# DLRM tower: embedding lookups, pairwise feature dot products, three-layer top MLP

A Trainium2 kernel in raw Bass, and a series of changes to it. Each change is traced through the code, then its result is given.

The batch of 2048 is handled as eight chunks of 256, in four pairs. Small tables are looked up by one-hot matmuls: the scalar engine splits each table into `table_hi` and shifts the ids, the vector engine makes `table_lo` and the one-hot parts, and the tensor engine sums into `oh_ps`. The other tables, and after the first pair the last small one, are gathered by gpsimd into six `rows` slots and transposed on the tensor engine, and the scalar engine copies both kinds into `feat`. Pairwise dot products go through `dot_ps`, `dots` (for the last chunk, spare space in `feat`) and a DRAM scratch into the layout that the MLP reads. Counted semaphores order every step between engines, and `ORDER` fixes the interleaving on the scalar and tensor engines.

## The inputs

The reference program's inputs, by name, type and shape:

~~~text
r_dense_features: float32 [2048, 128]
ids: int32 [2048, 26]
tbl_0: float32 [1000, 128]
tbl_1: float32 [1000, 128]
tbl_2: float32 [125000, 128]
tbl_3: float32 [1250, 128]
tbl_4: float32 [1000, 128]
tbl_5: float32 [12500, 128]
tbl_6: float32 [12500, 128]
tbl_7: float32 [12500, 128]
tbl_8: float32 [1000, 128]
tbl_9: float32 [1000, 128]
tbl_10: float32 [1000, 128]
tbl_11: float32 [12500, 128]
tbl_12: float32 [1000, 128]
tbl_13: float32 [1250, 128]
tbl_14: float32 [12500, 128]
tbl_15: float32 [12500, 128]
tbl_16: float32 [1000, 128]
tbl_17: float32 [1250, 128]
tbl_18: float32 [12500, 128]
tbl_19: float32 [1000, 128]
tbl_20: float32 [12500, 128]
tbl_21: float32 [1000, 128]
tbl_22: float32 [12500, 128]
tbl_23: float32 [1250, 128]
tbl_24: float32 [1000, 128]
tbl_25: float32 [1000, 128]
W_top1: float32 [607, 512]
b_top1: float32 [512]
W_top2: float32 [512, 256]
b_top2: float32 [256]
W_top3: float32 [256, 1]
~~~

## The kernel

This version passes the check below.

~~~python
import concourse.bass as bass
from concourse import mybir
from concourse.alu_op_type import AluOpType as ALU
from contextlib import ExitStack
import itertools
B, F, D = 2048, 26, 128
ROWS = [1000, 1000, 125000, 1250, 1000, 12500, 12500, 12500, 1000, 1000, 1000, 12500, 1000,
        1250, 12500, 12500, 1000, 1250, 12500, 1000, 12500, 1000, 12500, 1250, 1000, 1000]
N1, N2 = 512, 256
P = 128
NF = F + 1
SMALL = min(ROWS)
LOOKUPS = (12, 11, 11, 11)
NO = min(LOOKUPS)
ONEHOT = [f for f in range(F) if ROWS[f] == SMALL][:max(LOOKUPS)]
GATHERED = [f for f in range(F) if f not in ONEHOT]
CH = 256
TILES = CH // P
NCH = B // CH
BOTH = 2 * CH
NPAIR = NCH // 2
Q = 4
NI = NF
QS = CH // Q
PACK = 2
TILE = P // (Q // PACK)
ALONE = len(GATHERED) // 2
UNITS = 2 * ALONE + 1
UNIT = [GATHERED[2 * u:2 * u + 2] for u in range(ALONE)]
ODD = ONEHOT[NO]
RING = 6
RPP = 8
TP = SMALL // RPP
PARTS = 4
PROWS = RPP // PARTS
PLACES = 3
IDSLOTS = 6
RAWS = 8
GPU = 8
GUNITS = QS // GPU
NJ = NF - 1
PAIRS = NF * (NF - 1) // 2
DIST = NF // 2
ZC = -(-PAIRS // P)
ZR = PAIRS // ZC
ZI = ZR // DIST
LAYER2 = 4
FIRST = ("i0 s0 i1 s1 l0 c0 i2 s2 l1 c1 i3 s3 r0 l2 c2 i4 s4 r1 l3 c3 i5 s5 r2 l4 c4 s6 i6 r3 l5 c5 s7 i7 r4 "
         "l6 c6 s8 i8 r5 l7 c7 s9 i9 r6 f l8 c8 s10 i10 l9 c9 s11 i11 r8 l10 c10 r9 j0 l11 c11 e0 e1 e2 e3 r10 j1 "
         "e4 e5 g j2 e6 e7 r11 j3 j4 j5")
SECOND = ("l0 q12 l1 q13 q14 d0 d1 d2 d3 d4 d5 d6 c0 d7 c1 o0 r0 o1 o2 r1 o3 r2 o4 "
          "l2 c2 r3 i6 l3 c3 r4 i7 l4 c4 r5 i8 l5 c5 i9 l6 c6 r6 i10 l7 c7 r7 f l8 c8 r8 l9 c9 r9 l10 c10 r10 "
          "j0 m0 g m1 e0 e1 r11 e2 e3 e4 e5 e6 e7 r12 m2 j1 m3 r13 j2 j3 m4 r14 j4 j5")
LEAD = "l0 l1 r0 o0 o1 r1 d0 d1 d2 d3 d4 d5 d6 c0 d7 c1 r2 o2 r3 o3 o4 r4 "
THIRD = (LEAD + "l2 c2 l3 c3 r5 i6 l4 c4 r6 i7 l5 c5 i8 r7 f l6 c6 i9 l7 c7 r8 i10 l8 c8 r9 l9 c9 l10 c10 r10 "
         "j0 m0 g m1 r11 e0 e1 e2 e3 r12 e4 e5 e6 e7 r13 m2 j1 m3 r14 j2 j3 m4 j4 j5")
LAST = (LEAD + "l2 c2 l3 c3 r5 i6 l4 c4 r6 i7 l5 c5 i8 r7 f l6 c6 i9 l7 c7 r8 i10 l8 c8 r9 l9 c9 r10 g l10 c10 r11 "
        "m0 m1 r12 e0 e1 e2 e3 r13 e4 e5 e6 e7 r14")
TAIL = "k2 d0 d1 d2 d3 d4 d5 d6 d7 k3 k4 o0 o1 o2 o3 o4 m0 m1 m2 m3 m4"
ORDER = [FIRST, SECOND, THIRD, LAST, TAIL]
WEIGHT_DMAS = ZC + 6
DMA = 16
def steps(order):
    return [(step[0], int(step[1:] or 0)) for step in order.split()]
def looked(j):
    return sum(LOOKUPS[:j])
def unit_no(j, u):
    return UNITS * j - (j > 0) + u - (j == 0 and u > ALONE)
def pair(row):
    i, d = divmod(row, DIST)
    if i == NF - 1:
        return NJ - DIST + d, NF - 1
    i, j = divmod(i * (NJ + 1) + d + 1, NJ)
    return min(i, j), max(i, j)
assert sorted(pair(row) for row in range(PAIRS)) == [(a, b) for a in range(NF) for b in range(a + 1, NF)]
Z_DMAS = ZC + 2
def dlrm_tower(nc, dense_t, dense_f, idx, ids_t, tables, w1, b1, w2, b2, w3, y):
    fp32, fp32r, i32, i16 = mybir.dt.float32, mybir.dt.float32r, mybir.dt.int32, mybir.dt.int16
    ACT = mybir.ActivationFunctionType
    dots_dram = nc.dram_tensor("dots_scratch", (2, NI * (NJ + 1), CH), fp32, kind="Internal").ap()
    ctx = ExitStack()
    with ctx:
        def sb(name, shape, dt):
            return ctx.enter_context(nc.sbuf_tensor(name, shape, dt))
        def ps(name, shape, dt):
            return ctx.enter_context(nc.psum_tensor(name, shape, dt))
        def sem(name):
            return ctx.enter_context(nc.semaphore(name))
        feat = sb("feat", [P, 2, CH, NF], fp32)
        table_hi = sb("table_hi", [P, NO + 1, RPP * D], fp32r)
        table_lo = sb("table_lo", [P, NO + 1, RPP * D], fp32r)
        onehot = sb("onehot", [P, PLACES, PROWS, BOTH], fp32r)
        ids_bc = sb("ids_bc", [P, IDSLOTS, BOTH], i16)
        rows = sb("rows", [P, RING, 2, TILES, D], fp32)
        dense_sb = sb("dense_sb", [P, CH], fp32)
        idx_sb = sb("idx_sb", [P, 2, UNITS * 2 * TILES], i32)
        dots = sb("dots", [P, PACK * NJ * QS], fp32)
        zt = sb("zt", [P, ZC + 1, CH], fp32)
        w1_sb = sb("w1_sb", [P, ZC + 1, N1], fp32)
        w2_sb = sb("w2_sb", [P, N1 // P, N2], fp32)
        w3_sb = sb("w3_sb", [P, N2], fp32)
        b1_sb = sb("b1_sb", [P, N1 // P], fp32)
        b2_sb = sb("b2_sb", [P, N2], fp32)
        h1 = sb("h1", [P, N1 // P, CH], fp32)
        h2 = sb("h2", [P, TILES, N2], fp32)
        y_sb = sb("y_sb", [P, B // P], fp32)
        row_i = sb("row_i", [P, 1], i32)
        row_f = sb("row_f", [P, 1], fp32)
        ident = sb("ident", [P, P], fp32)
        diag = h1[:, 2, 0:P].bitcast(i32)
        w1_dense2 = h1[:, 0:2, :].rearrange("p a b -> p (a b)")
        def raw_table(u):
            slot = u % RAWS
            if slot < 3:
                return dots[:, slot * RPP * D:(slot + 1) * RPP * D]
            if slot == 3:
                return zt[:].rearrange("p c b -> p (c b)")
            if slot == 4:
                return h1[:].rearrange("p c b -> p (c b)")
            if slot == 7:
                return w2_sb[:].rearrange("p c n -> p (c n)")
            return w1_sb[:, 2 * (slot - 5):2 * (slot - 4), :].rearrange("p c n -> p (c n)")
        tr_ps = ps("tr_ps", [P, 2, 2, CH], fp32)
        oh_ps = ps("oh_ps", [P, 2, BOTH], fp32)
        dot_ps = ps("dot_ps", [P, 2, 512], fp32)
        mlp_ps = ps("mlp_ps", [P, 2, 512], fp32)
        idx_loaded = [sem(f"idx_loaded{p}") for p in range(2)]
        ids_loaded = [sem(f"ids_loaded{s}") for s in range(IDSLOTS)]
        rows_loaded = [sem(f"rows_loaded{s}") for s in range(RING)]
        dense_loaded = sem("dense_loaded")
        table_loaded = [sem(f"table_loaded{u}") for u in range(NO + 1)]
        dense_out = sem("dense_out")
        weights_loaded = sem("weights_loaded")
        iotas_made = sem("iotas_made")
        ids_shifted = sem("ids_shifted")
        row_f_made = sem("row_f_made")
        ident_made = sem("ident_made")
        hi_made = sem("hi_made")
        lo_made = sem("lo_made")
        w1_summed = sem("w1_summed")
        onehot_made = sem("onehot_made")
        onehot_read = sem("onehot_read")
        transposed = sem("transposed")
        transposed_out = sem("transposed_out")
        looked_up_out = sem("looked_up_out")
        dots_done = sem("dots_done")
        dots_out_act = sem("dots_out_act")
        dots_out_dve = sem("dots_out_dve")
        dots_stored = sem("dots_stored")
        z_loaded = [sem(f"z_loaded{p}") for p in range(2)]
        l1_done = sem("l1_done")
        h1_made = sem("h1_made")
        l2_done = sem("l2_done")
        h2_made = sem("h2_made")
        y_made = sem("y_made")
        y_stored = sem("y_stored")
        def onehot_part(m, part):
            return onehot[0:TP, (PARTS * m + part) % PLACES]
        def feat_view(par, fs):
            v = feat[:, par].rearrange("p b f -> p f b")
            return v[:, fs[0] + 1:fs[-1] + 2:max(fs[-1] - fs[0], 1)]
        def unit_view(u):
            if u == ALONE:
                return feat[:, :, :, ODD + 1]
            return feat_view(int(u > ALONE), UNIT[u % (ALONE + 1)])
        def spare(a, b):
            return feat[:, 0].rearrange("p b f -> p (b f)")[:, a:b]
        def z_of(n):
            if n >= NCH - 2:
                z = n - (NCH - 2)
                return spare(z * (ZC + 1) * CH, (z + 1) * (ZC + 1) * CH).rearrange("p (c b) -> p c b", b=CH)
            return zt[:]
        def dots_of(n):
            if n == NCH - 1:
                return spare(2 * (ZC + 1) * CH, 2 * (ZC + 1) * CH + PACK * NJ * QS)
            return dots[:]
        def dot_rows(t):
            return slice(TILE * t, TILE * t + PACK * NI)
        def dot_copy(n, v, t):
            dst = dots_of(n)[dot_rows(t)].rearrange("p (x g) -> p x g", g=QS)[:, :, v * GPU:(v + 1) * GPU]
            src = dot_ps[dot_rows(t), v % 2, 0:GPU * PACK * NJ].rearrange("p (g x) -> p x g", g=GPU)
            return dst, src
        block = ctx.enter_context(nc.Block())
        @block.sync
        def _(sp):
            def load_idx(j):
                if j >= 2:
                    sp.wait_ge(transposed, unit_no(j - 1, 0))
                sp.dma_start(idx_sb[:, j % 2, :], idx[j]).then_inc(idx_loaded[j % 2], DMA)
            def load_ids(m):
                if m >= IDSLOTS:
                    sp.wait_ge(onehot_made, PARTS * (m - IDSLOTS + 1))
                sp.dma_start(ids_bc[:, m % IDSLOTS, :], ids_t[m:m + 1, :].broadcast_to([P, BOTH])
                             ).then_inc(ids_loaded[m % IDSLOTS], DMA)
            def load_dense(n):
                if n:
                    sp.wait_ge(dense_out, n)
                sp.dma_start(dense_sb[:], dense_f[n]).then_inc(dense_loaded, DMA)
            def load_table(u):
                raw = raw_table(u)
                src = tables[ONEHOT[u]].rearrange("(r c) d -> r (c d)", c=RPP)
                if u >= RAWS:
                    sp.wait_ge(lo_made, u - RAWS + 1)
                if u == 4:
                    sp.wait_ge(ident_made, 1)
                sp.dma_start(raw[0:120], src[0:120]).then_inc(table_loaded[u], DMA)
                sp.dma_start(raw[120:TP], src[120:TP]).then_inc(table_loaded[u], DMA)
            def store_products(n):
                sp.wait_ge(dots_out_act, GUNITS * (n + 1))
                sp.wait_ge(dots_out_dve, GUNITS * (n + 1))
                products = dots_dram[n % 2, 0:NI * NJ, :].rearrange("(i j) b -> i j b", j=NJ)
                for q in range(Q):
                    row = TILE * (q // PACK) + NI * (q % PACK)
                    own = dots_of(n)[row:row + NI].rearrange("p (k j g) -> p k j g", k=PACK, j=NJ)
                    sp.dma_start(products[:, :, q * QS:(q + 1) * QS], own[:, q % PACK]).then_inc(dots_stored, DMA)
            def make_z(n):
                z = z_of(n)
                loaded = z_loaded[n % 2]
                if 0 < n < NCH - 2:
                    sp.wait_ge(l1_done, N1 // P * n)
                sp.dma_start(z[:, ZC, :], dense_t[n]).then_inc(loaded, DMA)
                sp.wait_ge(dots_stored, Q * DMA * (n + 1))
                for c in range(ZC):
                    i0, m = c * ZI, min(ZI, NF - 1 - c * ZI)
                    runs = dots_dram[n % 2, i0 * (NJ + 1) + 1:(i0 + m) * (NJ + 1) + 1, :]
                    sp.dma_start(z[0:m * DIST, c, :],
                                 runs.rearrange("(i d) b -> i d b", d=NJ + 1)[:, 0:DIST, :]
                                 ).then_inc(loaded, DMA)
                sp.dma_start(z[ZR - DIST:ZR, ZC - 1, :], dots_dram[n % 2, NI * NJ - DIST:NI * NJ, :]
                             ).then_inc(loaded, DMA)
            load_idx(0)
            for u in range(IDSLOTS):
                load_ids(u)
                load_table(u)
            for u in range(IDSLOTS, RAWS):
                load_table(u)
            load_dense(0)
            load_idx(1)
            for u in range(RAWS, NO + 1):
                load_table(u)
                load_ids(u - RAWS + IDSLOTS)
            for u in range(NO + 1 - RAWS + IDSLOTS, NO + 1):
                load_ids(u)
            load_dense(1)
            for u in range(3):
                load_ids(looked(1) + u)
            sp.wait_ge(lo_made, RAWS)
            for c in range(ZC):
                sp.dma_start(w1_sb[0:ZR, c, :], w1[D + c * ZR:D + (c + 1) * ZR, :]).then_inc(weights_loaded, DMA)
            sp.dma_start(w1_sb[:, ZC, :], w1[0:D, :]).then_inc(weights_loaded, DMA)
            sp.dma_start(w1_dense2, w1[D + PAIRS:, :]).then_inc(weights_loaded, DMA)
            sp.dma_start(w2_sb[:], w2.rearrange("(c p) n -> p c n", p=P)).then_inc(weights_loaded, DMA)
            sp.dma_start(w3_sb[:], w3.broadcast_to([P, N2])).then_inc(weights_loaded, DMA)
            sp.dma_start(b1_sb[:], b1).then_inc(weights_loaded, DMA)
            sp.dma_start(b2_sb[:], b2.broadcast_to([P, N2])).then_inc(weights_loaded, DMA)
            for j in range(NPAIR):
                n = 2 * j
                if j:
                    store_products(n - 1)
                    for u in range(IDSLOTS, NO - 2):
                        load_ids(looked(j) + u)
                    make_z(n - 1)
                    for u in range(NO - 2, NO):
                        load_ids(looked(j) + u)
                    load_dense(n + 1)
                if j < NPAIR - 1:
                    for u in range(0 if j else 3, IDSLOTS):
                        load_ids(looked(j + 1) + u)
                store_products(n)
                make_z(n)
                if j < NPAIR - 1:
                    load_dense(n + 2)
                if j < NPAIR - 2:
                    load_idx(j + 2)
            store_products(NCH - 1)
            make_z(NCH - 1)
            sp.wait_ge(y_made, TILES * NCH)
            sp.dma_start(y, y_sb[:]).then_inc(y_stored, DMA)
            sp.wait_ge(y_stored, DMA)
        @block.gpsimd
        def _(pool):
            nc.gpsimd.iota(row_i[:], [[1, 1]], base=0, channel_multiplier=-RPP)
            nc.gpsimd.iota(diag, [[1, P]], base=0, channel_multiplier=-1).then_inc(iotas_made, 1)
            for j, u in itertools.product(range(NPAIR), range(UNITS)):
                if j == 0 and u == ALONE:
                    continue
                i = unit_no(j, u)
                if u == 0:
                    pool.wait_ge(idx_loaded[j % 2], DMA * (j // 2 + 1))
                if i >= RING:
                    pool.wait_ge(transposed, i - RING + 1)
                for k in range(2):
                    f = ODD if u == ALONE else UNIT[u % (ALONE + 1)][k]
                    for t in range(TILES):
                        x = (2 * u + k) * TILES + t
                        nc.gpsimd.indirect_dma_start(
                            rows[:, i % RING, k, t, :], None, tables[f],
                            bass.IndirectOffsetOnAxis(ap=idx_sb[:, j % 2, x:x + 1], axis=0),
                        ).then_inc(rows_loaded[i % RING], DMA)
        @block.scalar
        def _(act):
            def split_hi(u):
                act.wait_ge(table_loaded[u], 2 * DMA)
                nc.scalar.activation(table_hi[0:TP, u, :], raw_table(u)[0:TP], ACT.Copy).then_inc(hi_made, 1)
            def shift_ids(m):
                act.wait_ge(ids_loaded[m % IDSLOTS], DMA * (m // IDSLOTS + 1))
                ids = ids_bc[:, m % IDSLOTS, :]
                nc.scalar.activation(ids, ids, ACT.Identity, bias=row_f[:, 0:1]).then_inc(ids_shifted, 1)
            def dense_to_feat(n):
                act.wait_ge(dense_loaded, DMA * (n + 1))
                nc.scalar.activation(feat_view(n % 2, [-1])[:, 0], dense_sb[:], ACT.Copy).then_inc(dense_out, 1)
            def transposed_to_feat(j, u):
                i = unit_no(j, u)
                act.wait_ge(transposed, i + 1)
                nc.scalar.activation(unit_view(u), tr_ps[:, i % 2], ACT.Copy).then_inc(transposed_out, 1)
            def looked_up_to_feat(j, u):
                m = looked(j) + u
                act.wait_ge(onehot_read, PARTS * (m + 1))
                if j:
                    act.wait_ge(dots_done, 2 * j * GUNITS)
                both = feat[:, :, :, ONEHOT[u] + 1]
                nc.scalar.activation(both, oh_ps[:, m % 2, :].rearrange("p (c b) -> p c b", c=2), ACT.Copy
                                     ).then_inc(looked_up_out, 1)
            def dots_to_sbuf(n, v):
                act.wait_ge(dots_done, n * GUNITS + v + 1)
                if v == 0 and 0 < n < NCH - 1:
                    act.wait_ge(dots_stored, Q * DMA * n)
                nc.scalar.activation(*dot_copy(n, v, 0), ACT.Copy).then_inc(dots_out_act, 1)
            def relu1(n, x):
                if n == 0 and x == 0:
                    act.wait_ge(weights_loaded, WEIGHT_DMAS * DMA)
                    act.wait_ge(w1_summed, 1)
                act.wait_ge(l1_done, n * (N1 // P) + x + 1)
                nc.scalar.activation(h1[:, x, :], mlp_ps[:, x % 2, 0:CH], ACT.Relu,
                                     bias=b1_sb[:, x:x + 1]).then_inc(h1_made, 1)
            act.wait_ge(iotas_made, 1)
            nc.scalar.activation(row_f[:], row_i[:], ACT.Copy).then_inc(row_f_made, 1)
            act.wait_ge(row_f_made, 1)
            for j in range(NPAIR + 1):
                n = 2 * j
                for kind, x in steps(ORDER[j]):
                    if kind == "i":
                        shift_ids(looked(j) + x)
                    if kind == "j":
                        shift_ids(looked(j + 1) + x)
                    if kind == "s":
                        split_hi(x)
                    if kind == "c":
                        looked_up_to_feat(j, x)
                    if kind == "r":
                        transposed_to_feat(j, x)
                    if kind == "q":
                        transposed_to_feat(j - 1, x)
                    if kind == "f":
                        dense_to_feat(n)
                    if kind == "g":
                        dense_to_feat(n + 1)
                    if kind == "d":
                        dots_to_sbuf(n - 1, x)
                    if kind == "e":
                        dots_to_sbuf(n, x)
                    if kind in "kom" and x < LAYER2:
                        relu1(n - 3 + "kom".index(kind), x)
        @block.vector
        def _(dve):
            dve.wait_ge(iotas_made, 1)
            nc.vector.tensor_scalar(ident[:], diag, 0.0, None, ALU.is_equal).then_inc(ident_made, 1)
            def split_lo(u):
                dve.wait_ge(hi_made, u + 1)
                nc.vector.tensor_tensor(table_lo[0:TP, u, :], raw_table(u)[0:TP],
                                        table_hi[0:TP, u, :].bitcast(fp32), ALU.subtract).then_inc(lo_made, 1)
            def make_part(m, part):
                if part == 0:
                    dve.wait_ge(ids_shifted, m + 1)
                if PARTS * m + part >= PLACES:
                    dve.wait_ge(onehot_read, PARTS * m + part + 1 - PLACES)
                for c in range(PROWS):
                    last = nc.vector.tensor_scalar(onehot_part(m, part)[:, c, :], ids_bc[0:TP, m % IDSLOTS, :],
                                                   float(part * PROWS + c), None, ALU.is_equal)
                last.then_inc(onehot_made, 1)
            def dots_to_sbuf(n):
                for v in range(GUNITS):
                    dve.wait_ge(dots_done, n * GUNITS + v + 1)
                    if v == 0 and 0 < n < NCH - 1:
                        dve.wait_ge(dots_stored, Q * DMA * n)
                    nc.vector.tensor_copy(*dot_copy(n, v, 1)).then_inc(dots_out_dve, 1)
            def layer3(n):
                if n:
                    dve.wait_ge(y_made, n * TILES)
                for t in range(TILES):
                    dve.wait_ge(l2_done, n * TILES + t + 1)
                    nc.vector.tensor_tensor(h2[:, t, :], mlp_ps[:, t, 0:N2], b2_sb[:], ALU.add).then_inc(h2_made, 1)
                for t in range(TILES):
                    dve.wait_ge(h2_made, n * TILES + t + 1)
                    nc.vector.scalar_tensor_tensor(h2[:, t, :], h2[:, t, :], 0.0, w3_sb[:], ALU.max, ALU.mult,
                                                   accum_out=y_sb[:, n * TILES + t:n * TILES + t + 1]
                                                   ).then_inc(y_made, 1)
            for u in range(NO + 1):
                split_lo(u)
                for part in range(PARTS):
                    make_part(u, part)
            dve.wait_ge(weights_loaded, WEIGHT_DMAS * DMA)
            nc.vector.tensor_tensor(w1_sb[:, ZC, :], w1_sb[:, ZC, :], w1_dense2, ALU.add).then_inc(w1_summed, 1)
            for j in range(NPAIR):
                n = 2 * j
                if j:
                    for i in range(PLACES, 2 * PARTS + PLACES):
                        make_part(looked(j) + i // PARTS, i % PARTS)
                    dots_to_sbuf(n - 1)
                    layer3(n - 2)
                    for i in range(2 * PARTS + PLACES, NO * PARTS):
                        make_part(looked(j) + i // PARTS, i % PARTS)
                if j < NPAIR - 1:
                    for i in range(PLACES):
                        make_part(looked(j + 1) + i // PARTS, i % PARTS)
                dots_to_sbuf(n)
                if 0 < j < NPAIR - 1:
                    layer3(n - 1)
            dots_to_sbuf(NCH - 1)
            for n in range(NCH - 3, NCH):
                layer3(n)
        @block.tensor
        def _(pe):
            def transposes(j, u):
                i = unit_no(j, u)
                pe.wait_ge(rows_loaded[i % RING], DMA * TILES * 2 * (i // RING + 1))
                if i == 0:
                    pe.wait_ge(ident_made, 1)
                if i >= 2:
                    pe.wait_ge(transposed_out, i - 1)
                for k in range(2):
                    for t in range(TILES):
                        last = nc.tensor.transpose(tr_ps[:, i % 2, k, t * P:(t + 1) * P], rows[:, i % RING, k, t, :],
                                                   ident[:])
                last.then_inc(transposed, 1)
            def lookup(j, u):
                m = looked(j) + u
                if j == 0:
                    pe.wait_ge(hi_made, u + 1)
                    pe.wait_ge(lo_made, u + 1)
                if m >= 2:
                    pe.wait_ge(looked_up_out, m - 1)
                for part in range(PARTS):
                    pe.wait_ge(onehot_made, PARTS * m + part + 1)
                    for table in (table_hi, table_lo):
                        for c in range(PROWS):
                            row = part * PROWS + c
                            last = nc.tensor.matmul(oh_ps[:, m % 2, :], table[0:TP, u, row * D:(row + 1) * D],
                                                    onehot_part(m, part)[:, c, :],
                                                    start=(table is table_hi and row == 0),
                                                    stop=(table is table_lo and row == RPP - 1))
                    last.then_inc(onehot_read, 1)
            def dot_products(n, v):
                if v == 0:
                    pe.wait_ge(transposed_out, unit_no(n // 2, UNITS if n % 2 else ALONE + (n > 0)))
                    pe.wait_ge(looked_up_out, looked(n // 2 + 1))
                    pe.wait_ge(dense_out, n + 1)
                if n or v >= 2:
                    pe.wait_ge(dots_out_act, n * GUNITS + v - 1)
                    pe.wait_ge(dots_out_dve, n * GUNITS + v - 1)
                for gi in range(GPU):
                    for t in range(Q // PACK):
                        b0 = Q * (v * GPU + gi) + PACK * t
                        batches = feat[:, n % 2, b0:b0 + PACK, :]
                        last = nc.tensor.matmul(dot_ps[dot_rows(t), v % 2, gi * PACK * NJ:(gi + 1) * PACK * NJ],
                                                batches.rearrange("p q f -> p (q f)"),
                                                batches[:, :, 0:NJ],
                                                start=True, stop=True)
                last.then_inc(dots_done, 1)
            def layer1(n, x):
                if x == 0:
                    pe.wait_ge(z_loaded[n % 2], DMA * Z_DMAS * (n // 2 + 1))
                    if n == 0:
                        pe.wait_ge(weights_loaded, WEIGHT_DMAS * DMA)
                        pe.wait_ge(w1_summed, 1)
                if x < 2 and n:
                    pe.wait_ge(h2_made, n * TILES - 1 + x)
                if x >= 2:
                    pe.wait_ge(h1_made, n * (N1 // P) + x - 1)
                for c in range(ZC + 1):
                    m = ZR if c < ZC else P
                    last = nc.tensor.matmul(mlp_ps[:, x % 2, 0:CH], w1_sb[0:m, c, x * P:(x + 1) * P],
                                            z_of(n)[0:m, c, :], start=(c == 0), stop=(c == ZC))
                last.then_inc(l1_done, 1)
            def layer2(n):
                for t in range(TILES):
                    for c in range(N1 // P):
                        if t == 0 and c in (0, N1 // P - 1):
                            pe.wait_ge(h1_made, (N1 // P) * (n + 1) - (c == 0))
                        last = nc.tensor.matmul(mlp_ps[:, t, 0:N2], h1[:, c, t * P:(t + 1) * P],
                                                w2_sb[:, c, :], start=(c == 0), stop=(c == N1 // P - 1))
                    last.then_inc(l2_done, 1)
            for j in range(NPAIR + 1):
                n = 2 * j
                for kind, x in steps(ORDER[j]):
                    if kind == "l":
                        lookup(j, x)
                    if kind == "r":
                        transposes(j, x)
                    if kind == "q":
                        transposes(j - 1, x)
                    if kind == "d":
                        dot_products(n - 1, x)
                    if kind == "e":
                        dot_products(n, x)
                    if kind in "kom" and x < LAYER2:
                        layer1(n - 3 + "kom".index(kind), x)
                    if kind in "kom" and x == LAYER2:
                        layer2(n - 3 + "kom".index(kind))
def kernel(**inputs):
    import numpy as np
    import concourse.bacc as bacc
    from concourse.bass_utils import run_bass_kernel_spmd
    nc = bacc.Bacc("TRN2", target_bir_lowering=False, num_devices=1, dynamic_dma_scratch_size=4096)
    ids = np.ascontiguousarray(inputs["ids"])
    dense = np.asarray(inputs["r_dense_features"])
    ids16 = ids.view(np.int16).reshape(B, F, -1)[:, :, 0]
    def grouped(a):
        return a.reshape(Q, QS, -1).transpose(1, 0, 2).reshape(CH, -1)
    def rows_of(n, fs):
        return grouped(ids[n * CH:(n + 1) * CH, fs]).reshape(TILES, P, -1).transpose(1, 2, 0).reshape(P, -1)
    idx = np.stack([np.concatenate([rows_of(n, GATHERED), rows_of(n, [ODD]), rows_of(n + 1, [ODD]),
                                    rows_of(n + 1, GATHERED)], 1) for n in range(0, NCH, 2)])
    looked_up = np.concatenate([np.concatenate([grouped(ids16[n * CH:(n + 1) * CH, ONEHOT[:LOOKUPS[n // 2]]]).T
                                                for n in (2 * j, 2 * j + 1)], 1) for j in range(NPAIR)])
    place = {ab: row for row, ab in enumerate((a, b) for a in range(NF) for b in range(a + 1, NF))}
    order = np.r_[0:D, [D + place[pair(row)] for row in range(PAIRS)], D + PAIRS:2 * D + PAIRS]
    arrays = {
        "dense_t": dense.reshape(NCH, CH, D).transpose(0, 2, 1),
        "dense_f": np.stack([grouped(dense[n * CH:(n + 1) * CH]).T for n in range(NCH)]),
        "idx": idx,
        "ids_t": looked_up,
    }
    for f in range(F):
        arrays[f"tbl_{f}"] = inputs[f"tbl_{f}"]
    arrays["W_top1"], arrays["W_top2"] = np.asarray(inputs["W_top1"])[order], inputs["W_top2"]
    arrays["b_top1"] = np.asarray(inputs["b_top1"]).reshape(-1, P).T
    for name in ("b_top2", "W_top3"):
        arrays[name] = np.asarray(inputs[name]).reshape(1, N2)
    arrays = {name: np.ascontiguousarray(a) for name, a in arrays.items()}
    aps = {name: nc.dram_tensor(name + "_dram", a.shape, mybir.dt.from_np(a.dtype), kind="ExternalInput").ap()
           for name, a in arrays.items()}
    y = nc.dram_tensor("y_dram", (P, B // P), mybir.dt.float32, kind="ExternalOutput").ap()
    dlrm_tower(nc, aps["dense_t"], aps["dense_f"], aps["idx"], aps["ids_t"], [aps[f"tbl_{f}"] for f in range(F)],
               aps["W_top1"], aps["b_top1"], aps["W_top2"], aps["b_top2"], aps["W_top3"], y)
    r = run_bass_kernel_spmd(nc, [{name + "_dram": a for name, a in arrays.items()}], core_ids=[0])
    return r.results[0]["y_dram"].T.reshape(B, 1)
~~~

## The check

Each version is built for the chip and then run in the instruction-level simulator with its race detector on. The run must end, and the outputs must be finite and agree with the reference within bounds. A version can fail by a data race (a PSUM bank conflict among them), a semaphore race, a deadlock, NaN or inf, wrong values, a read of memory that it has not written, or a refusal by the build. The simulator fills memory that was never written with NaN and refuses most reads of bytes that still belong to an earlier tile.

## Change 1, to the kernel above

~~~diff
--- before.py
+++ after.py
@@ -35,6 +35,10 @@
 PROWS = RPP // PARTS
 PLACES = 3
 IDSLOTS = 6
+RUNS = 3
+RUN = BOTH // RUNS + 1
+GAP = 1
+WIDE = RUNS * RUN
 RAWS = 8
 GPU = 8
 GUNITS = QS // GPU
@@ -64,6 +68,8 @@
     return [(step[0], int(step[1:] or 0)) for step in order.split()]
 def looked(j):
     return sum(LOOKUPS[:j])
+def in_runs(j, u):
+    return j > 0 and u > 1 and u % 2 == 0
 def unit_no(j, u):
     return UNITS * j - (j > 0) + u - (j == 0 and u > ALONE)
 def pair(row):
@@ -89,8 +95,8 @@
         feat = sb("feat", [P, 2, CH, NF], fp32)
         table_hi = sb("table_hi", [P, NO + 1, RPP * D], fp32r)
         table_lo = sb("table_lo", [P, NO + 1, RPP * D], fp32r)
-        onehot = sb("onehot", [P, PLACES, PROWS, BOTH], fp32r)
-        ids_bc = sb("ids_bc", [P, IDSLOTS, BOTH], i16)
+        onehot = sb("onehot", [P, PLACES, PROWS, WIDE + 1], fp32r)
+        ids_bc = sb("ids_bc", [P, IDSLOTS, RUNS * (RUN + GAP)], i16)
         rows = sb("rows", [P, RING, 2, TILES, D], fp32)
         dense_sb = sb("dense_sb", [P, CH], fp32)
         idx_sb = sb("idx_sb", [P, 2, UNITS * 2 * TILES], i32)
@@ -190,7 +196,7 @@
             def load_ids(m):
                 if m >= IDSLOTS:
                     sp.wait_ge(onehot_made, PARTS * (m - IDSLOTS + 1))
-                sp.dma_start(ids_bc[:, m % IDSLOTS, :], ids_t[m:m + 1, :].broadcast_to([P, BOTH])
+                sp.dma_start(ids_bc[:, m % IDSLOTS, :], ids_t[m:m + 1, :].broadcast_to([P, RUNS * (RUN + GAP)])
                              ).then_inc(ids_loaded[m % IDSLOTS], DMA)
             def load_dense(n):
                 if n:
@@ -369,13 +375,16 @@
                 dve.wait_ge(hi_made, u + 1)
                 nc.vector.tensor_tensor(table_lo[0:TP, u, :], raw_table(u)[0:TP],
                                         table_hi[0:TP, u, :].bitcast(fp32), ALU.subtract).then_inc(lo_made, 1)
-            def make_part(m, part):
+            def make_part(m, part, runs=False):
                 if part == 0:
                     dve.wait_ge(ids_shifted, m + 1)
                 if PARTS * m + part >= PLACES:
                     dve.wait_ge(onehot_read, PARTS * m + part + 1 - PLACES)
+                ids = ids_bc[0:TP, m % IDSLOTS, 0:BOTH]
+                if runs:
+                    ids = ids_bc[0:TP, m % IDSLOTS, :].rearrange("p (g x) -> p g x", g=RUNS)[:, :, 0:RUN]
                 for c in range(PROWS):
-                    last = nc.vector.tensor_scalar(onehot_part(m, part)[:, c, :], ids_bc[0:TP, m % IDSLOTS, :],
+                    last = nc.vector.tensor_scalar(onehot_part(m, part)[:, c, 0:WIDE if runs else BOTH], ids,
                                                    float(part * PROWS + c), None, ALU.is_equal)
                 last.then_inc(onehot_made, 1)
             def dots_to_sbuf(n):
@@ -405,11 +414,11 @@
                 n = 2 * j
                 if j:
                     for i in range(PLACES, 2 * PARTS + PLACES):
-                        make_part(looked(j) + i // PARTS, i % PARTS)
+                        make_part(looked(j) + i // PARTS, i % PARTS, in_runs(j, i // PARTS))
                     dots_to_sbuf(n - 1)
                     layer3(n - 2)
                     for i in range(2 * PARTS + PLACES, NO * PARTS):
-                        make_part(looked(j) + i // PARTS, i % PARTS)
+                        make_part(looked(j) + i // PARTS, i % PARTS, in_runs(j, i // PARTS))
                 if j < NPAIR - 1:
                     for i in range(PLACES):
                         make_part(looked(j + 1) + i // PARTS, i % PARTS)
@@ -446,7 +455,7 @@
                         for c in range(PROWS):
                             row = part * PROWS + c
                             last = nc.tensor.matmul(oh_ps[:, m % 2, :], table[0:TP, u, row * D:(row + 1) * D],
-                                                    onehot_part(m, part)[:, c, :],
+                                                    onehot_part(m, part)[:, c, 0:BOTH],
                                                     start=(table is table_hi and row == 0),
                                                     stop=(table is table_lo and row == RPP - 1))
                     last.then_inc(onehot_read, 1)
@@ -523,6 +532,10 @@
                                     rows_of(n + 1, GATHERED)], 1) for n in range(0, NCH, 2)])
     looked_up = np.concatenate([np.concatenate([grouped(ids16[n * CH:(n + 1) * CH, ONEHOT[:LOOKUPS[n // 2]]]).T
                                                 for n in (2 * j, 2 * j + 1)], 1) for j in range(NPAIR)])
+    wide = np.pad(looked_up, ((0, 0), (0, RUNS * (RUN + GAP) - BOTH)))
+    runs = np.pad(wide[:, 0:WIDE].reshape(-1, RUNS, RUN), ((0, 0), (0, 0), (0, GAP))).reshape(wide.shape)
+    looked_up = np.stack([runs[looked(j) + u] if in_runs(j, u) else wide[looked(j) + u]
+                          for j in range(NPAIR) for u in range(LOOKUPS[j])])
     place = {ab: row for row, ab in enumerate((a, b) for a in range(NF) for b in range(a + 1, NF))}
     order = np.r_[0:D, [D + place[pair(row)] for row in range(PAIRS)], D + PAIRS:2 * D + PAIRS]
     arrays = {
~~~

The change stores the ids of some lookups as three runs of `RUN` separated by `GAP`, and has `make_part` read those lookups through a three-run view into a widened `onehot`. Two things are to be checked: whether the layout `make_part` reads from `ids_bc` matches the one the host wrote for every lookup and part, and whether the `tensor_scalar` input and output views pair their elements in order.

The host stores row `looked(j) + u` from `runs` where `in_runs(j, u)` holds: `j` 1 to 3 and `u` 2, 4, 6, 8, 10. The first loop's `i` of 3 to 10 covers part 3 of `u` 0, all of `u` 1 and parts 0 to 2 of `u` 2; the second's 11 to 43 covers the rest. Both pass `in_runs(j, i // PARTS)` with the `j` that picks the row. The calls without the argument serve `j` 0, or `u` 0 of the next pair, where `in_runs` is false. Every part reads the layout written, and the DMA and `shift_ids` fill all 516 columns.

The input view has 3 rows of 171 at a step of 172, and its element 171g + x is batch column 171g + x. The output is 513 contiguous columns, an equal count. By the Trainium skill's page "VectorE: DVE Perf Modes", two-port modes need outermost dims even, or odd and equal; 3 and 513 are neither, so one ordered stream pairs them. Column 512 takes a padding id inside its own 514-wide row, and the matmul reads `0:BOTH`, all written.

Verdict: it passes the check.

Result: the version passed the check.

## Change 2, on top of change 1

~~~diff
--- before.py
+++ after.py
@@ -414,7 +414,7 @@
                 n = 2 * j
                 if j:
                     for i in range(PLACES, 2 * PARTS + PLACES):
-                        make_part(looked(j) + i // PARTS, i % PARTS, in_runs(j, i // PARTS))
+                        make_part(looked(j) + i // PARTS, i % PARTS)
                     dots_to_sbuf(n - 1)
                     layer3(n - 2)
                     for i in range(2 * PARTS + PLACES, NO * PARTS):
~~~

The change drops the `in_runs` argument from the `make_part` calls of the first loop, so those calls read `ids_bc` as one span of `BOTH`. Two things are to be checked: whether each part built there reads the layout the host wrote for its lookup, and whether all four parts of a lookup split between the two loops put the same batch in each `onehot` column.

The first loop's `i` runs from 3 to 10, so it builds part 3 of `u` 0, all of `u` 1 and parts 0 to 2 of `u` 2. The host stores `u` 0 and `u` 1 from `wide`, and a flat read suits them. For `u` 2 with `j` 1 to 3 it stores `runs`: batches 0 to 170 at positions 0 to 170, a gap at 171, batches 171 to 341 at 172 to 342, a gap at 343, then batch 342 at 344. Read flat, column `c` holds batch `c` - 1 from 172, batch `c` - 2 from 344, and padding id 0 at 171 and 343.

Part 3 of `u` 2 is `i` 11, in the second loop, and still reads the runs. Parts 0 to 2 match ids with remainder 0 to 5 modulo 8, and part 3 matches 6 and 7. Column 200 therefore adds batch 199's row for the first six remainders and batch 200's for the last two: two rows, one or none. The matmuls sum this into `oh_ps`, and `looked_up_to_feat` stores it, so in three pairs the 341 columns from 171 on feed wrong vectors to the dot products, except where the two ids happen to give the same sum.

Verdict: it gives wrong values.

Result: the version gave wrong values.

~~~text
output 0 (2048, 1): relative error 4.270e-02 (under 2e-2 is asked for); farthest at (1292, 0): 0.8014023303985596 for 0.7017983198165894
~~~

## Change 3, on top of change 1

~~~diff
--- before.py
+++ after.py
@@ -418,7 +418,7 @@
                     dots_to_sbuf(n - 1)
                     layer3(n - 2)
                     for i in range(2 * PARTS + PLACES, NO * PARTS):
-                        make_part(looked(j) + i // PARTS, i % PARTS, in_runs(j, i // PARTS))
+                        make_part(looked(j) + i // PARTS, i % PARTS)
                 if j < NPAIR - 1:
                     for i in range(PLACES):
                         make_part(looked(j + 1) + i // PARTS, i % PARTS)
~~~

The change drops the `in_runs` argument from the `make_part` calls of the second loop, while the first loop's calls keep it. Two things are to be checked: whether parts of one lookup built in different loops agree on the batch held by each `onehot` column, and whether each lookup of the second loop reads `ids_bc` in the layout the host gave it.

Lookup `u` 2 is split between the loops: `i` 8, 9 and 10 build parts 0 to 2 in the first, `i` 11 builds part 3 in the second. For `j` 1 to 3 the host stores it as runs, with gaps at positions 171 and 343. Parts 0 to 2 skip the gaps, so each column holds its own batch. Part 3 now reads positions 0 to 511 flat, so column `c` holds batch `c` - 1 from 172 and `c` - 2 from 344. One column of `oh_ps` thus takes id remainders 0 to 5 from its own batch and 6 and 7 from a neighbour.

The second loop also builds all four parts of `u` 3 to 10. The odd ones come from `wide` and are read as stored. Lookups 4, 6, 8 and 10 are stored as runs and read flat: from column 172 on each column but 343 selects a neighbour's row, and columns 171 and 343 select table row 0 through the padding id. `looked_up_to_feat` copies column to batch unchanged, so five of eleven lookups put wrong vectors into `feat` for `j` 1 to 3. The semaphore counts are unchanged, so the run ends with wrong values.

Verdict: it gives wrong values.

Result: the version gave wrong values.

~~~text
output 0 (2048, 1): relative error 1.276e-01 (under 2e-2 is asked for); farthest at (900, 0): 0.19668494164943695 for 0.38238584995269775
~~~
